# A change to a kernel

A Trainium2 kernel in raw Bass. Each change is traced through the code before it is run; then its result is given, and at the end why.

## The inputs

The reference program's inputs, by name, type and shape:

~~~text
L0_attn_x: float32 [4, 512, 128]
L0_attn_Wq: float32 [128, 128]
L0_attn_bq: float32 [128]
L0_attn_Wk: float32 [128, 128]
L0_attn_bk: float32 [128]
L0_attn_Wv: float32 [128, 128]
L0_attn_bv: float32 [128]
L0_ffn_W_enc: float32 [128, 256]
L0_ffn_b_enc: float32 [256]
L0_ffn_W_s2c: float32 [256, 64]
L0_ffn_b_s2c: float32 [64]
L0_ffn_Wr: float32 [64, 8]
L0_ffn_br: float32 [8]
L0_ffn_W1: float32 [8, 64, 128]
L0_ffn_b1: float32 [8, 128]
L0_ffn_W2: float32 [8, 128, 64]
L0_ffn_b2: float32 [8, 64]
L0_ffn_W_c2s: float32 [64, 256]
L0_ffn_b_c2s: float32 [256]
L0_ffn_W_dec: float32 [256, 128]
L0_ffn_b_dec: float32 [128]
L0_ffn_ln_g: float32 [128]
L0_ffn_ln_b: float32 [128]
~~~

## The kernel

This version passes the check below. Parts that the changes do not touch are left out, as marked.

~~~python
from contextlib import ExitStack
import concourse.bass as bass
from concourse import mybir
ALU = mybir.AluOpType
ACT = mybir.ActivationFunctionType
AX_X = mybir.AxisListType.X
F32 = mybir.dt.float32
BF16 = mybir.dt.bfloat16
U32 = mybir.dt.uint32
P = 128
EPS = 1e-5
WARM_UP = 6
def attention_moe_block(
    nc: bass.Bass,
    x, Wq, bq, Wk, bk, Wv, bv,
    W_enc, b_enc, W_s2c, b_s2c, Wr, br, W1, b1, W2, b2,
    W_c2s, b_c2s, W_dec, b_dec, ln_g, ln_b,
    out,
):
    B, S, D = x.shape
    H = W_enc.shape[1]
    M = W_s2c.shape[1]
    E = Wr.shape[1]
    EH = W1.shape[2]
    T = S // P
    TH = T // 2
    SH = S // 2
    HC = H // P
    assert D == P and EH == P and M == 64 and E == 8 and T * D == 512 and HC == 2
    SCALE = float(D) ** -0.5
    R_ENC, R_C2S, R_B1 = 0, HC, 2 * HC
    R_S2C = R_B1 + E
    ROWS = R_S2C + 1
    x_dram = x.rearrange("b (p t) d -> b p t d", t=T)
    out_dram = out.rearrange("b (p t) d -> b p t d", t=T)
    gates_dram = [nc.dram_tensor(f"gates{b}", [E, S], F32) for b in range(B)]
    with ExitStack() as ctx:
        def sb(name, shape, dt=F32):
            return ctx.enter_context(nc.sbuf_tensor(name, shape, dt))
        def psum(name, shape):
            return ctx.enter_context(nc.psum_tensor(name, shape, F32))
        def sem(name):
            return ctx.enter_context(nc.semaphore(name))
# ... lines 44 to 124 left out
        LN_X, LN_ATT, LN_MID, LN_DEC, LN_Z = range(5)
        HALVES = [(0, TH), (TH, T)]
        def parts(n, b):
            if n in (LN_ATT, LN_MID):
                return HALVES
            if n == LN_X:
                return HALVES if b < 2 else [(0, T)]
            if n == LN_DEC and b == 1:
                return HALVES
            return HALVES if b == B - 1 else [(0, T)]
        def parts_done(n, b, i):
            return sum(len(parts(n, k)) for k in range(b)) + i + 1
        stats = sb("stats", [P, 5, 2, T, 6])
        mean_var = sb("mean_var", [P, 5, 2, T, 2])
# ... lines 139 to 144 left out
        zeros = sb("zeros", [P, 4 * P], BF16)
        ps_s = psum("ps_s", [P, 2, S])
        ps_t = psum("ps_t", [P, S])
        ps_a = psum("ps_a", [P, S])
        ps_o = psum("ps_o", [P, 2, S])
        ps_c = psum("ps_c", [P, 2, S])
        def xnT_halves(b):
            return [(ps_a, 0, S)] if b else [(ps_a, 0, SH), (ps_t, SH, S)]
        def y_halves(b):
            return [(ps_a, 0, S)] if b else [(ps_o[:, 0], 0, SH), (ps_o[:, 1], SH, S)]
        def cont_bank(b):
            return ps_a if b else ps_t
        def attn_out(t):
            return ps_o[:, t // TH, t % TH * P:(t % TH + 1) * P]
        def enc_bank(b, c):
            return (ps_c if b == 0 else ps_o)[:, c]
        def logit_banks(b):
            return ps_c if b == 0 else ps_o
        HIDDEN_BANKS = [(ps_s, ps_c, ps_s, ps_c), (ps_s, ps_c, ps_o, ps_s), (ps_o, ps_s, ps_o, ps_s)]
        FETCHES = [(0, 1), (1, 2), (2, 4), (4, 6), (6, 8)]
        FETCH_OF = [j for j, (e0, e1) in enumerate(FETCHES) for _ in range(e0, e1)]
        def hidden_banks(b, e):
            banks = HIDDEN_BANKS[min(max(b - 1, 0), 2)][e // 2]
            return banks[:, :, e % 2 * SH:(e % 2 + 1) * SH]
        def spikes2_bank(b, h, c):
            return (ps_s if b == B - 1 and c else ps_c)[:, h, c * SH:(c + 1) * SH]
        def gates_bank(b):
            return ps_a if b == B - 1 else ps_c[:, 1]
        def token_halves(ap):
            return ap.rearrange("p (h s) -> p h s", h=2)
        def decoded_bank(b, t):
            if b == B - 1:
                return ps_a if t >= TH else ps_t
            if b == 0:
                return ps_a
            return ps_t if b == 1 and t < TH else ps_c[:, 0]
        def decoded(b, t):
            return decoded_bank(b, t)[:, t * P:(t + 1) * P]
        d_x = [[sem(f"d_x{b}{i}") for i in range(1 if b else 2)] for b in range(B)]
        d_qk = sem("d_qk")
        d_qk_bias = sem("d_qk_bias")
        d_wv = sem("d_wv")
        d_rows = sem("d_rows")
        d_enc = sem("d_enc")
        d_s2c = sem("d_s2c")
        d_router = sem("d_router")
        d_w1 = sem("d_w1")
        d_w2 = sem("d_w2")
        d_c2s = sem("d_c2s")
        d_dec = sem("d_dec")
        d_ln = sem("d_ln")
        d_gate_out = [sem(f"d_gate_out{b}") for b in range(B)]
        d_gate_in = [[sem(f"d_gate_in{i}{j}") for j in range(len(FETCHES))] for i in range(2)]
        d_out = sem("d_out")
        g_zero = sem("g_zero")
        g_const = sem("g_const")
        g_centre = sem("g_centre")
# ... lines 202 to 227 left out
        pe_moe = sem("pe_moe")
        pe_c2s = sem("pe_c2s")
        pe_dec = sem("pe_dec")
        a_warm = sem("a_warm")
# ... lines 232 to 244 left out
        a_moe = sem("a_moe")
        a_c2s = sem("a_c2s")
        a_dec_square = sem("a_dec_square")
        a_zn = sem("a_zn")
        v_zeros = sem("v_zeros")
# ... lines 250 to 269 left out
        v_gate = sem("v_gate")
        v_gated = sem("v_gated")
        v_z1 = sem("v_z1")
        v_z = sem("v_z")
        v_mean = sem("v_mean")
# ... lines 275 to 278 left out
        def _(sp):
            def row(vec, n=1):
                return vec.rearrange("(a d) -> a d", a=n)
            sp.dma_start(x_in[:, 0, 0:TH], x_dram[0, :, 0:TH]).then_inc(d_x[0][0], 16)
            sp.dma_start(x_in[:, 0, TH:T], x_dram[0, :, TH:T]).then_inc(d_x[0][1], 16)
            sp.dma_start(w_qkv[:, 2], Wv).then_inc(d_wv, 16)
            sp.dma_start(bv_row[:, :], row(bv)).then_inc(d_wv, 16)
            sp.dma_start(bias_rows[R_ENC:R_ENC + HC, :], row(b_enc, HC)).then_inc(d_rows, 16)
            sp.dma_start(bias_rows[R_C2S:R_C2S + HC, :], row(b_c2s, HC)).then_inc(d_rows, 16)
            sp.dma_start(bias_rows[R_B1:R_B1 + E, :], b1).then_inc(d_rows, 16)
            for half in range(2):
                sp.dma_start(bias_rows[R_S2C:R_S2C + 1, half * M:(half + 1) * M], row(b_s2c)).then_inc(d_rows, 16)
            sp.dma_start(x_in[:, 1], x_dram[1]).then_inc(d_x[1][0], 16)
            sp.dma_start(w_s2c_raw[:, :, :], W_s2c.rearrange("(c p) m -> p c m", p=P)).then_inc(d_s2c, 16)
            sp.dma_start(w_enc[:, :], W_enc).then_inc(d_enc, 16)
            for half in range(2):
                sp.dma_start(w_r[half * M:(half + 1) * M], Wr).then_inc(d_router, 16)
            sp.dma_start(br_all[:, :], br.partition_broadcast(P)).then_inc(d_router, 16)
            sp.dma_start(w2[:, :, :], W2.rearrange("e h m -> h e m")).then_inc(d_w2, 16)
            sp.dma_start(b2_rows[:, :], b2).then_inc(d_w2, 16)
            sp.dma_start(w_dec_raw[:, :, :], W_dec.rearrange("(c p) d -> p c d", p=P)).then_inc(d_dec, 16)
            sp.dma_start(b_dec_all[:, :], b_dec.partition_broadcast(P)).then_inc(d_dec, 16)
            for half in range(2):
                sp.dma_start(w1[half * M:(half + 1) * M], W1.rearrange("e m h -> m e h")).then_inc(d_w1, 16)
            sp.dma_start(x_in[:, 2], x_dram[2]).then_inc(d_x[2][0], 16)
            for half in range(2):
                sp.dma_start(w_c2s[half * M:(half + 1) * M], W_c2s).then_inc(d_c2s, 16)
            sp.dma_start(g_all[:, :], ln_g.partition_broadcast(P)).then_inc(d_ln, 16)
            sp.dma_start(b_all[:, :], ln_b.partition_broadcast(P)).then_inc(d_ln, 16)
            sp.dma_start(x_in[:, 3], x_dram[3]).then_inc(d_x[3][0], 16)
            def store(b, i):
                t0, t1 = parts(LN_Z, b)[i]
                if b == 1:
                    sp.wait_ge(g_out, 1)
                else:
                    sp.wait_ge(v_out, T * (b // 2) + t1 + (T if b == B - 1 else 0))
                sp.dma_start(out_dram[b, :, t0:t1], x_out[:, b, t0:t1]).then_inc(d_out, 16)
            for b in range(B):
                sp.wait_ge(d_gate_out[b], 16)
                if b >= 2:
                    sp.wait_ge(v_gated, E * (b - 1))
                for j, (e0, e1) in enumerate(FETCHES):
                    sp.dma_start(gate_all[:, b % 2, e0:e1],
                                 gates_dram[b].ap()[e0:e1].partition_broadcast(P)).then_inc(d_gate_in[b % 2][j], 16)
                if b == 2:
                    store(0, 0)
            store(1, 0)
            store(2, 0)
            for i in range(2):
                store(B - 1, i)
            sp.wait_ge(d_out, 16 * parts_done(LN_Z, B - 1, 1))
        @block.gpsimd
        def _(pool):
            nc.gpsimd.memset(ident[:, :], 0.0).then_inc(g_zero, 1)
            nc.gpsimd.memset(centre[:, :], -1.0 / P).then_inc(g_zero, 1)
            nc.gpsimd.memset(warm[:, :], 0.0).then_inc(g_warm, 1)
            nc.gpsimd.memset(minus_half[:, :], -0.5).then_inc(g_const, 1)
            pool.wait_ge(g_zero, 2)
            nc.gpsimd.affine_select(out=ident[:, :], in_=ident[:, :], compare_op=ALU.not_equal, fill=1.0, base=0,
                                    pattern=[[-1, P]], channel_multiplier=1).then_inc(g_const, 1)
            nc.gpsimd.affine_select(out=centre[:, :], in_=centre[:, :], compare_op=ALU.not_equal, fill=1.0 - 1.0 / P,
                                    base=0, pattern=[[-1, P]], channel_multiplier=1).then_inc(g_centre, 1)
            nc.gpsimd.memset(inv_row[:, :], 1.0 / P).then_inc(g_centre, 1)
            nc.gpsimd.memset(ones[:, :], 1.0).then_inc(g_ones, 1)
            def inverse_std(n, b, i):
                t0, t1 = parts(n, b)[i]
                part = (slice(None), n, b % 2, slice(t0, t1))
                pool.wait_ge(v_veps[n], parts_done(n, b, i))
                nc.gpsimd.tensor_tensor(rstd[part], var_eps[part], minus_half[:, t0:t1], ALU.pow).then_inc(g_rstd[n], 1)
            def minus_means(b):
                pool.wait_ge(g_rstd[LN_Z], b + 1)
                pool.wait_ge(v_mean, 1)
                nc.gpsimd.tensor_tensor(mean_rstd[:, b % 2], minus_mean[:, b % 2], rstd[:, LN_Z, b % 2],
                                        ALU.mult).then_inc(g_mean, 1)
            def z_add(b):
                pool.wait_ge(a_zn, T)
                nc.gpsimd.tensor_tensor(x_out[:, b], zn[:, b % 2], x_mid[:, b], ALU.add).then_inc(g_out, 1)
# ... lines 356 to 377 left out
            for m in (2, 3):
                for h in range(2):
                    inverse_std(LN_ATT, m, h)
                    inverse_std(LN_MID, m, h)
            inverse_std(LN_DEC, 0, 0)
            inverse_std(LN_Z, 0, 0)
            inverse_std(LN_DEC, 1, 0)
            inverse_std(LN_DEC, 1, 1)
            inverse_std(LN_Z, 1, 0)
            minus_means(1)
            z_add(1)
            inverse_std(LN_DEC, 2, 0)
            inverse_std(LN_Z, 2, 0)
            inverse_std(LN_DEC, B - 1, 0)
# ... lines 392 to 395 left out
        def _(act):
            def w_out():
                act.wait_ge(pe_wqk, 1)
                act.wait_ge(d_qk_bias, 32)
                for i in range(2):
                    nc.scalar.activation(w_qkT[:, i], ps_c[:, 0, i * D:(i + 1) * D], ACT.Identity,
                                         bias=b_qk[:, i:i + 1], scale=float(P)).then_inc(a_wqk, 1)
            def w_a_out():
                act.wait_ge(pe_wa, 1)
                nc.scalar.activation(w_a[:, :], ps_c[:, 1, 0:D], ACT.Identity, scale=SCALE / P ** 2).then_inc(a_wa, 1)
            def xnT_out(b, halves=(0, 1)):
                for i, (bank, s0, s1) in enumerate(xnT_halves(b)):
                    if i not in halves:
                        continue
                    act.wait_ge(pe_xnT, b + i + (b > 0) + 1)
                    if b == 0:
                        act.wait_ge(g_ones, 1)
                    nc.scalar.activation(xnT[:, b % 2, s0:s1], bank[:, s0:s1], ACT.Identity,
                                         bias=ones[:, 0:1]).then_inc(a_xnT, 1)
            def y_out(b):
                for i, (bank, s0, s1) in enumerate(y_halves(b)):
                    act.wait_ge(pe_y, b + i + (b > 0) + 1)
                    nc.scalar.activation(yT[:, b % 2, s0:s1], bank[:, s0:s1], ACT.Identity).then_inc(a_y, 1)
            def values_out(b):
                act.wait_ge(pe_v, b + 1)
                nc.scalar.activation(v[:, b % 2], (ps_a[:, :] if b else ps_o[:, 1]).rearrange("p (t d) -> p t d", t=T),
                                     ACT.Identity).then_inc(a_v, 1)
            def exps(b, t):
                act.wait_ge(v_max, T * b + t + 1)
                nc.scalar.activation(probs[:, b % 2, t], ps_s[:, t % 2], ACT.Exp, bias=neg_max[:, b % 2, t:t + 1],
                                     accum_out=prob_sum[:, b % 2, t:t + 1]).then_inc(a_exp, 1)
            def pT_out(b, t):
                act.wait_ge(pe_pT, T * b + t + 1)
                nc.scalar.activation(probsT[:, b % 2, t], ps_t[:, :].rearrange("p (k q) -> p k q", k=T),
                                     ACT.Identity).then_inc(a_pT, 1)
            def attn_squares(b, h):
                act.wait_ge(pe_o, 2 * b + h + 1)
                for t in range(TH * h, TH * (h + 1)):
                    nc.scalar.activation(squares[:, b % 2, t], attn_out(t), ACT.Square,
                                         accum_out=square_sum[:, b % 2, t:t + 1]).then_inc(a_square, 1)
            def hT_out(b):
                act.wait_ge(pe_hT, b + 1)
                nc.scalar.activation(hT[:, b % 2], ps_a[:, :], ACT.Identity).then_inc(a_hT, 1)
            def spike(b, c):
                act.wait_ge(pe_enc, HC * b + c + 1)
                nc.scalar.activation(spikes[:, b % 2, c], enc_bank(b, c), ACT.Tanh,
                                     bias=bias_half[:, c:c + 1], scale=0.5).then_inc(a_enc, 1)
            def cont_out(b):
                act.wait_ge(pe_cont, b + 1)
                if b == 0:
                    act.wait_ge(v_bcont, 1)
                nc.scalar.activation(cont[:, b % 2], cont_bank(b)[:, 0:SH], ACT.Identity, bias=b_cont[:, :]).then_inc(a_cont, 1)
            def second_exp(b):
                act.wait_ge(v_diff, b + 1)
                nc.scalar.activation(e2[:, b % 2], top_diff[:, b % 2], ACT.Exp).then_inc(a_e2, 1)
            def gate_out(b):
                act.wait_ge(pe_gT, b + 1)
                if b == 0:
                    act.wait_ge(g_zero_rows, 4)
                if b >= 2:
                    act.wait_ge(d_gate_out[b - 2], 16)
                nc.scalar.activation(gateT[0:E, b % 2], gates_bank(b)[0:E], ACT.Identity).then_inc(a_gT, 1)
                act.wait_ge(a_gT, b + 1)
                act.dma_start(gates_dram[b].ap(), gateT[0:E, b % 2]).then_inc(d_gate_out[b], 16)
            def moe_out(b):
                act.wait_ge(pe_moe, b + 1)
                nc.scalar.activation(moeT[:, b % 2], ps_t[:, 0:SH], ACT.Identity).then_inc(a_moe, 1)
            def spike2(b, c):
                act.wait_ge(pe_c2s, b + 1)
                nc.scalar.activation(spikes2[:, b % 2, c].rearrange("p (h s) -> p h s", h=2),
                                     ps_c[:, :, c * SH:(c + 1) * SH], ACT.Tanh,
                                     bias=bias_half[:, HC + c:HC + c + 1], scale=0.5).then_inc(a_c2s, 1)
            def spike2_last(h, c):
                b = B - 1
                act.wait_ge(pe_c2s, b + c + 1)
                nc.scalar.activation(spikes2[:, b % 2, c, h * SH:(h + 1) * SH], spikes2_bank(b, h, c),
                                     ACT.Tanh, bias=bias_half[:, HC + c:HC + c + 1], scale=0.5).then_inc(a_c2s, 1)
            def dec_square(b, i):
                if b == B - 1:
                    act.wait_ge(pe_dec, parts_done(LN_DEC, b, i))
                else:
                    act.wait_ge(v_z1, parts_done(LN_DEC, b, i))
                for t in range(*parts(LN_DEC, b)[i]):
                    nc.scalar.activation(dec_squares[:, b % 2, t], decoded(b, t), ACT.Square,
                                         accum_out=dec_square_sum[:, b % 2, t:t + 1]).then_inc(a_dec_square, 1)
            def z_norm(b):
                act.wait_ge(g_mean, 1)
                act.wait_ge(g_rstd[LN_Z], b + 1)
                for t in range(T):
                    nc.scalar.activation(zn[:, b % 2, t], z[:, b % 2, t], ACT.Identity, bias=mean_rstd[:, b % 2, t:t + 1],
                                         scale=rstd[:, LN_Z, b % 2, t:t + 1]).then_inc(a_zn, 1)
            def z_centre(h):
                act.wait_ge(v_mean, h + 2)
                for t in range(*HALVES[h]):
                    nc.scalar.activation(zn[:, (B - 1) % 2, t], z[:, (B - 1) % 2, t], ACT.Identity,
                                         bias=minus_mean[:, (B - 1) % 2, t:t + 1]).then_inc(a_zn, 1)
            for i, weight in enumerate((Wq, Wk)):
# ... lines 493 to 600 left out
        def _(pe):
            def fold_qk():
                pe.wait_ge(g_centre, 2)
                pe.wait_ge(d_qk, 32)
                for i in range(2):
                    mm = nc.tensor.matmul(ps_c[:, 0, i * D:(i + 1) * D], w_qkv[:, i], centre[:, :],
                                          start=True, stop=True)
                mm.then_inc(pe_wqk, 1)
            def fold_v():
                pe.wait_ge(d_wv, 32)
                nc.tensor.matmul(ps_s[:, 1, 0:D], centre[:, :], w_qkv[:, 2], start=True, stop=False)
            def fold_bv():
                nc.tensor.matmul(ps_s[:, 1, 0:D], inv_row[:, :], bv_row[:, :], start=False, stop=True).then_inc(pe_wv, 1)
            def fold_a():
                pe.wait_ge(a_wqk, 2)
                nc.tensor.matmul(ps_c[:, 1, 0:D], w_qkT[:, 0], w_qkT[:, 1], start=True, stop=True).then_inc(pe_wa, 1)
            def warm_up(count):
                for _ in range(count):
                    nc.tensor.matmul(ps_t[:, :], zeros[:, 0:P], zeros[:, :], start=True, stop=True)
# ... lines 620 to 633 left out
            def project_y(b):
                if b == 0:
                    pe.wait_ge(a_wa, 1)
                for i, (bank, s0, s1) in enumerate(y_halves(b)):
                    pe.wait_ge(a_xnT, b + i + (b > 0) + 1)
                    nc.tensor.matmul(bank[:, s0:s1], w_a[:, :], xnT[:, b % 2, s0:s1],
                                     start=True, stop=True).then_inc(pe_y, 1)
            def project_v(b):
                if b == 0:
                    pe.wait_ge(v_wv, 3)
                    pe.wait_ge(a_y, 2)
                else:
                    pe.wait_ge(a_y, b + 2)
                for t in range(T):
                    mm = nc.tensor.matmul((ps_a if b else ps_o[:, 1])[:, t * P:(t + 1) * P],
                                          xnT[:, b % 2, t * P:(t + 1) * P], wv[:, :], start=True, stop=True)
                mm.then_inc(pe_v, 1)
            def scores(b, t):
                if b == 0 and t == 0:
                    pe.wait_ge(a_xnT, 2)
                if b == 0:
                    pe.wait_ge(a_y, t // TH + 1)
                elif t == 0:
                    pe.wait_ge(a_y, b + 2)
                if b == 0 and t == 1:
                    pe.wait_ge(v_wv, 3)
                if b == B - 1 and t < 2:
                    pe.wait_ge(v_gated, 6)
                elif T * b + t >= 2:
                    pe.wait_ge(a_exp, T * b + t - 1)
                nc.tensor.matmul(ps_s[:, t % 2], yT[:, b % 2, t * P:(t + 1) * P], xnT[:, b % 2],
                                 start=True, stop=True).then_inc(pe_s, 1)
            def turn_probs(b, t):
                pe.wait_ge(a_exp, T * b + t + 1)
                if T * b + t >= 1:
                    pe.wait_ge(a_pT, T * b + t)
                if t == 0 and b == 2:
                    pe.wait_ge(a_cont, 1)
                if t == 0 and b == B - 1:
                    pe.wait_ge(a_moe, 1)
                for k in range(T):
                    mm = nc.tensor.transpose(ps_t[:, k * P:(k + 1) * P], probs[:, b % 2, t, k * P:(k + 1) * P],
                                             ident[:, :])
                mm.then_inc(pe_pT, 1)
            def attend(b, t):
# ... lines 679 to 681 left out
                if b >= 1 and t % TH == 0:
                    pe.wait_ge(v_mid, T * (b - 1) + t + TH)
                if b == B - 1 and t == 0:
                    pe.wait_ge(v_logit, B - 2)
# ... lines 686 to 690 left out
            def turn_h(b):
                pe.wait_ge(v_hn, T * (b + 1))
                if b < 2:
                    pe.wait_ge(a_v, b + 2)
                elif b == 2:
                    pe.wait_ge(a_cont, b)
                else:
                    pe.wait_ge(v_z1, 1)
                    pe.wait_ge(a_dec_square, T)
                for t in range(T):
                    mm = nc.tensor.transpose(ps_a[:, t * P:(t + 1) * P], hn[:, b % 2, t], ident[:, :])
                mm.then_inc(pe_hT, 1)
            def encode(b, c):
                pe.wait_ge(a_hT, b + 1)
                if c == 0:
                    if b == 0:
                        pe.wait_ge(d_enc, 16)
                        pe.wait_ge(v_bdec, 1)
                        pe.wait_ge(v_b2, 1)
                    elif b < B - 1:
                        pe.wait_ge(v_mid, T * (b + 2))
                    else:
# ... lines 713 to 715 left out
            def to_cont(b):
                if b == 0:
                    pe.wait_ge(a_pT, 2 * T)
                elif b == 1:
                    pe.wait_ge(a_v, B)
                else:
# ... lines 722 to 729 left out
            def route(b):
                pe.wait_ge(a_cont, b + 1)
                if b == 0:
                    pe.wait_ge(d_router, 48)
                for u in range(TH):
                    for h in range(2):
                        half = slice(h * M, (h + 1) * M)
                        mm = nc.tensor.matmul(logit_banks(b)[:, h, u * E:(u + 1) * E],
                                              cont[half, b % 2, u * P:(u + 1) * P], w_r[half, :], start=True, stop=True)
                mm.then_inc(pe_logit, 1)
            def turn_gates(b):
                pe.wait_ge(v_gate, 9 * (b + 1))
                if b == 1 or b == 2:
                    pe.wait_ge(a_c2s, HC * b)
                for t in range(T):
                    mm = nc.tensor.transpose(gates_bank(b)[0:E, t * P:(t + 1) * P], gate[:, b % 2, t], ident[:, :])
                mm.then_inc(pe_gT, 1)
            def hidden_pair(b, p):
                if b == 0 and p == 0:
                    pe.wait_ge(d_w1, 32)
                if b < 2:
                    if p == 1:
                        pe.wait_ge(a_gT, b + 1)
                    if p >= 2:
                        pe.wait_ge(v_gated, E * b + 2 * (p - 1))
                elif b == 2:
                    if p == 0:
                        pe.wait_ge(v_gated, E + 6)
                    elif p == 1:
                        pe.wait_ge(a_gT, b + 1)
                        pe.wait_ge(v_z1, parts_done(LN_DEC, 1, 1))
                        pe.wait_ge(a_dec_square, T * b)
                    elif p == 2:
                        pe.wait_ge(v_logit, B)
                    else:
                        pe.wait_ge(v_gated, E * b + 2)
                else:
                    pe.wait_ge(v_gated, (E * 2 + 6, E * 3, E * 3 + 2, E * 3 + 4)[p])
                for e in range(2 * p, 2 * p + 2):
                    for h in range(2):
                        half = slice(h * M, (h + 1) * M)
                        mm = nc.tensor.matmul(hidden_banks(b, e)[:, h], w1[half, e], cont[half, b % 2],
                                              start=True, stop=True)
                mm.then_inc(pe_h, 1)
            def expert_biases(b):
                pe.wait_ge(a_gT, b + 1)
                if b == 0:
                    pe.wait_ge(v_b2, 1)
                    pe.wait_ge(d_w2, 32)
                if b + 2 < B:
                    pe.wait_ge(a_pT, T * (b + 3))
                elif b == 2:
                    pe.wait_ge(v_z1, parts_done(LN_DEC, 1, 0))
                    pe.wait_ge(a_dec_square, T + TH)
                else:
                    pe.wait_ge(a_moe, b)
                for h in range(2):
                    nc.tensor.matmul(ps_t[h * M:(h + 1) * M, 0:SH], b2_plus[:, :], gateT[:, b % 2, h * SH:(h + 1) * SH],
                                     start=True, stop=False)
            def expert_out(b, e):
                pe.wait_ge(v_gated, E * b + e + 1)
                for h in range(2):
                    mm = nc.tensor.matmul(ps_t[h * M:(h + 1) * M, 0:SH], w2[:, e], gated[:, e, h * SH:(h + 1) * SH],
                                          start=False, stop=(e == E - 1))
                if e == E - 1:
                    mm.then_inc(pe_moe, 1)
            def to_spikes(b):
                pe.wait_ge(a_moe, b + 1)
                if b == 0:
                    pe.wait_ge(d_c2s, 32)
                if b == B - 1:
                    pe.wait_ge(v_z1, parts_done(LN_DEC, b - 1, 0))
                    pe.wait_ge(a_dec_square, T * b)
                for c in range(HC):
                    for h in range(2):
                        half = slice(h * M, (h + 1) * M)
                        mm = nc.tensor.matmul(spikes2_bank(b, h, c), w_c2s[half, c * P:(c + 1) * P],
                                              moeT[half, b % 2], start=True, stop=True)
                    if b == B - 1 or c == HC - 1:
                        mm.then_inc(pe_c2s, 1)
            def decode_bias(b, t0, t1):
                nc.tensor.matmul(decoded_bank(b, t0)[:, t0 * P:t1 * P].rearrange("p (t d) -> p t d", d=D),
                                 ones_bf[:, :], b_dec_stack[:, :].unsqueeze(1).to_broadcast([P, t1 - t0, D]),
                                 start=True, stop=False)
            def decode_last(h):
                b = B - 1
                t0, t1 = HALVES[h]
                decode_bias(b, t0, t1)
                for c in range(HC):
                    pe.wait_ge(a_c2s, HC * b + HC * h + c + 1)
                    for t in range(t0, t1):
                        mm = nc.tensor.matmul(decoded(b, t), spikes2[:, b % 2, c, t * P:(t + 1) * P], w_dec[:, c],
                                              start=False, stop=(c == HC - 1 and t == t1 - 1))
                mm.then_inc(pe_dec, 1)
            def decode(b, t):
                if b == 0 and t == 0:
                    pe.wait_ge(v_bdec, 7)
                if t == 0:
                    pe.wait_ge(a_c2s, HC * (b + 1))
                if b == 0 and t == 0:
                    pe.wait_ge(a_hT, 3)
                last = any(t == t1 - 1 for _, t1 in parts(LN_DEC, b))
                for t0, t1 in parts(LN_DEC, b):
                    if t == t0:
                        decode_bias(b, t0, t1)
                for c in range(HC):
                    mm = nc.tensor.matmul(decoded(b, t), spikes2[:, b % 2, c, t * P:(t + 1) * P], w_dec[:, c],
                                          start=False, stop=(last and c == HC - 1))
                if last:
                    mm.then_inc(pe_dec, 1)
# ... lines 840 to 851 left out
            pe.wait_ge(d_rows, 16 * 5)
            nc.tensor.transpose(ps_c[:, 0, 0:ROWS], bias_rows[:, :], ident[0:ROWS, 0:ROWS]).then_inc(pe_bias, 1)
            turn_probs(0, 0)
            scores(0, 2)
# ... lines 856 to 863 left out
            for h in range(2):
                for c in range(HC):
                    mm = nc.tensor.matmul(ps_c[h * M:(h + 1) * M, 1, 0:1], w_s2c[:, c], ones[:, 0:1],
                                          start=(c == 0), stop=(c == HC - 1))
            mm.then_inc(pe_bcont, 1)
# ... lines 869 to 880 left out
            for c in range(HC):
                mm = nc.tensor.matmul(ps_c[:, 0, 0:D], ones[:, :], w_dec[:, c], start=(c == 0), stop=(c == HC - 1))
            mm.then_inc(pe_bdec, 1)
            scores(1, 3)
# ... lines 885 to 905 left out
            for b in range(2):
# ... lines 907 to 922 left out
                else:
                    decode(b - 1, 0)
                    decode(b - 1, 1)
                attend(m, 2)
                turn_probs(m, 3)
                if more:
                    project_y(m + 1)
                else:
                    decode(b - 1, 2)
                    decode(b - 1, 3)
                attend(m, 3)
                if more:
                    project_v(m + 1)
                hidden_pair(b, 0)
                hidden_pair(b, 1)
                expert_biases(b)
                for e in range(4):
                    expert_out(b, e)
                hidden_pair(b, 2)
                hidden_pair(b, 3)
# ... lines 943 to 949 left out
                for e in range(4, E):
                    expert_out(b, e)
                to_cont(n)
                to_spikes(b)
# ... lines 954 to 957 left out
            turn_gates(2)
            decode(1, 0)
            decode(1, 1)
            to_cont(3)
            decode(1, 2)
            decode(1, 3)
            route(3)
            hidden_pair(2, 2)
            hidden_pair(2, 1)
            expert_biases(2)
            turn_gates(3)
            expert_out(2, 0)
            expert_out(2, 1)
            hidden_pair(2, 3)
            for e in range(2, 6):
                expert_out(2, e)
            hidden_pair(3, 0)
            expert_out(2, 6)
            expert_out(2, 7)
            hidden_pair(3, 1)
            to_spikes(2)
            hidden_pair(3, 2)
            hidden_pair(3, 3)
            for t in range(T):
                decode(2, t)
            expert_biases(3)
            for e in range(E):
                expert_out(3, e)
            to_spikes(3)
            for h in range(2):
                decode_last(h)
        @block.vector
        def _(dve):
            def statistics(n, b, i, source):
                t0, t1 = parts(n, b)[i]
                part = slice(t0, t1)
                for t in range(t0, t1):
                    nc.vector.bn_stats(stats[:, n, b % 2, t], source(t)).then_inc(v_stats[n], 1)
                for t in range(t0, t1):
                    dve.wait_ge(v_stats[n], T * b + t + 1)
                    nc.vector.bn_aggr(mean_var[:, n, b % 2, t], stats[:, n, b % 2, t]).then_inc(v_mv[n], 1)
                dve.wait_ge(v_mv[n], T * b + t1)
                nc.vector.tensor_scalar(var_eps[:, n, b % 2, part], mean_var[:, n, b % 2, part, 1], EPS, None,
                                        ALU.add).then_inc(v_veps[n], 1)
            def normed(n, b, i, source, result, done):
                t0, t1 = parts(n, b)[i]
                dve.wait_ge(g_rstd[n], parts_done(n, b, i))
                for t in range(t0, t1):
                    nc.vector.tensor_scalar(result(t), source(t), mean_var[:, n, b % 2, t, 0:1], inv(n, b, t),
                                            ALU.subtract, ALU.mult).then_inc(done, 1)
            def inv(n, b, t):
                return rstd[:, n, b % 2, t:t + 1]
            def x_stats(b, i=0):
                dve.wait_ge(d_x[b][0 if b else i], 16)
                statistics(LN_X, b, i, lambda t: x_in[:, b, t])
            def x_norm(b):
                for i in range(len(parts(LN_X, b))):
                    normed(LN_X, b, i, lambda t: x_in[:, b, t], lambda t: xn[:, b % 2, t], v_xn)
            def row_max(b, t):
                dve.wait_ge(pe_s, T * b + t + 1)
                nc.vector.tensor_reduce(neg_max[:, b % 2, t:t + 1], ps_s[:, t % 2], AX_X, ALU.max,
                                        negate=True).then_inc(v_max, 1)
            def attn_var(b, h):
                dve.wait_ge(a_exp, T * b + TH * (h + 1))
                part = slice(TH * h, TH * (h + 1))
                nc.vector.scalar_tensor_tensor(eps_term[:, b % 2, part], prob_sum[:, b % 2, part], EPS,
                                               prob_sum[:, b % 2, part], ALU.mult, ALU.mult).then_inc(v_epst, 1)
                dve.wait_ge(v_epst, 2 * b + h + 1)
                dve.wait_ge(a_square, T * b + TH * (h + 1))
                nc.vector.scalar_tensor_tensor(var_eps[:, LN_ATT, b % 2, part], square_sum[:, b % 2, part], 1.0 / D,
                                               eps_term[:, b % 2, part], ALU.mult,
                                               ALU.add).then_inc(v_veps[LN_ATT], 1)
            def mid_stats(b, h):
                dve.wait_ge(g_rstd[LN_ATT], parts_done(LN_ATT, b, h))
                for t in range(TH * h, TH * (h + 1)):
                    nc.vector.scalar_tensor_tensor(x_mid[:, b, t], attn_out(t), inv(LN_ATT, b, t), x_in[:, b, t],
                                                   ALU.mult, ALU.add).then_inc(v_mid, 1)
                dve.wait_ge(v_mid, T * b + TH * (h + 1))
                statistics(LN_MID, b, h, lambda t: x_mid[:, b, t])
            def mid_norm(b, h):
                normed(LN_MID, b, h, lambda t: x_mid[:, b, t], lambda t: hn[:, b % 2, t], v_hn)
# ... lines 1039 to 1053 left out
            def router_index(b):
                i = b % 2
                for t in range(T):
                    nc.vector.max_index(top_no[:, i, t], top[:, i, t], logits[:, i, t]).then_inc(v_topno, 1)
            def router_gates(b):
                i = b % 2
                def wide(w):
                    return w[:, i].unsqueeze(2).to_broadcast([P, T, E])
                count = 9 * b
                if b == 0:
# ... lines 1064 to 1073 left out
                dve.wait_ge(v_gate, count + 4)
                nc.vector.tensor_tensor(w_second[:, i], e2[:, i], w_first[:, i], ALU.mult).then_inc(v_gate, 1)
                nc.vector.tensor_tensor(pick1[:, i], pick1[:, i], wide(w_first), ALU.mult).then_inc(v_gate, 1)
                dve.wait_ge(v_gate, count + 5)
                nc.vector.tensor_tensor(pick2[:, i], pick2[:, i], wide(w_second), ALU.mult).then_inc(v_gate, 1)
                dve.wait_ge(v_gate, count + 7)
                nc.vector.tensor_tensor(gate[:, i], pick1[:, i], pick2[:, i], ALU.add).then_inc(v_gate, 2)
            def gate_hidden(b, e):
                pair = (0, 2, 1, 3)[e // 2] if b == 2 else e // 2
                dve.wait_ge(pe_h, E // 2 * b + pair + 1)
                dve.wait_ge(d_gate_in[b % 2][FETCH_OF[e]], 16 * (b // 2 + 1))
                if e == 0 and b >= 1:
                    dve.wait_ge(pe_moe, b)
                nc.vector.scalar_tensor_tensor(token_halves(gated[:, e]), hidden_banks(b, e), b1_minus[:, e:e + 1],
                                               token_halves(gate_all[:, b % 2, e]),
                                               ALU.max, ALU.mult).then_inc(v_gated, 1)
            def dec_scale(b, i):
                t0, t1 = parts(LN_DEC, b)[i]
                if b == B - 1:
                    dve.wait_ge(a_dec_square, T * b + t1)
                else:
                    dve.wait_ge(pe_dec, parts_done(LN_DEC, b, i))
                if b == 0:
                    dve.wait_ge(d_ln, 32)
                nc.vector.tensor_tensor(z1[:, b % 2, t0:t1],
                                        decoded_bank(b, t0)[:, t0 * P:t1 * P].rearrange("p (t d) -> p t d", d=D),
                                        g_all[:, :].unsqueeze(1).to_broadcast([P, t1 - t0, D]),
                                        ALU.mult).then_inc(v_z1, 1)
            def dec_var(b, i):
                t0, t1 = parts(LN_DEC, b)[i]
                dve.wait_ge(a_dec_square, T * b + t1)
                nc.vector.tensor_scalar(var_eps[:, LN_DEC, b % 2, t0:t1], dec_square_sum[:, b % 2, t0:t1], 1.0 / D, EPS,
                                        ALU.mult, ALU.add).then_inc(v_veps[LN_DEC], 1)
            def z_scale(b, i):
                t0, t1 = parts(LN_Z, b)[i]
                decoded_part = [end for _, end in parts(LN_DEC, b)].index(t1)
                dve.wait_ge(g_rstd[LN_DEC], parts_done(LN_DEC, b, decoded_part))
                dve.wait_ge(v_z1, parts_done(LN_DEC, b, decoded_part))
                for t in range(t0, t1):
                    nc.vector.scalar_tensor_tensor(z[:, b % 2, t], z1[:, b % 2, t], inv(LN_DEC, b, t), b_all[:, :],
                                                   ALU.mult, ALU.add).then_inc(v_z, 1)
            def z_stats(b, i):
                dve.wait_ge(v_z, T * b + parts(LN_Z, b)[i][1])
                statistics(LN_Z, b, i, lambda t: z[:, b % 2, t])
            def z_means(b, i):
                t0, t1 = parts(LN_Z, b)[i]
                nc.vector.tensor_scalar(minus_mean[:, b % 2, t0:t1], mean_var[:, LN_Z, b % 2, t0:t1, 0], -1.0, None,
                                        ALU.mult).then_inc(v_mean, 1)
            def z_centre(b):
                for t in range(T):
                    nc.vector.tensor_scalar(zn[:, b % 2, t], z[:, b % 2, t], mean_var[:, LN_Z, b % 2, t, 0:1], None,
                                            ALU.subtract).then_inc(v_zn, 1)
            def z_add(b, i):
                dve.wait_ge(g_rstd[LN_Z], parts_done(LN_Z, b, i))
                for t in range(*parts(LN_Z, b)[i]):
                    if b < B - 1:
                        dve.wait_ge(v_zn, T * (b // 2) + t + 1)
                    else:
                        dve.wait_ge(a_zn, T + t + 1)
                    nc.vector.scalar_tensor_tensor(x_out[:, b, t], zn[:, b % 2, t], inv(LN_Z, b, t),
                                                   x_mid[:, b, t], ALU.mult, ALU.add).then_inc(v_out, 1)
# ... lines 1135 to 1138 left out
            dve.wait_ge(pe_wv, 1)
            nc.vector.bn_stats(wv_stats[:, :], ps_s[:, 1, 0:D]).then_inc(v_wv, 1)
            dve.wait_ge(v_wv, 1)
            nc.vector.bn_aggr(wv_mean[:, :], wv_stats[:, :]).then_inc(v_wv, 1)
            dve.wait_ge(v_wv, 2)
            nc.vector.tensor_scalar(wv[:, :], ps_s[:, 1, 0:D], wv_mean[:, 0:1], None, ALU.subtract).then_inc(v_wv, 1)
            x_stats(1, 0)
            row_max(0, 0)
# ... lines 1147 to 1149 left out
            dve.wait_ge(pe_bias, 1)
            nc.vector.tensor_copy(bias_cols[:, :], ps_c[:, 0, 0:ROWS]).then_inc(v_bias, 1)
            dve.wait_ge(v_bias, 1)
            nc.vector.tensor_scalar(bias_half[:, 0:HC], bias_cols[:, R_ENC:R_ENC + HC], 0.5, None,
# ... lines 1154 to 1174 left out
            dve.wait_ge(pe_bcont, 1)
            nc.vector.tensor_tensor(b_cont[:, :], ps_c[:, 1, 0:1], bias_cols[:, R_S2C:R_S2C + 1], ALU.add).then_inc(
                v_bcont, 1)
            dve.wait_ge(g_zero_rows, 1)
# ... lines 1179 to 1193 left out
            dve.wait_ge(g_zero_rows, 3)
            nc.vector.tensor_tensor(b2_plus[0:E, :], ps_c[0:E, 1, 0:M], b2_rows[:, :], ALU.add).then_inc(v_b2, 1)
            x_norm(2)
            mid_stats(1, 0)
# ... lines 1198 to 1225 left out
            for e in range(4):
                gate_hidden(0, e)
            mid_stats(2, 1)
            gate_hidden(0, 4)
            gate_hidden(0, 5)
            mid_norm(2, 1)
            gate_hidden(0, 6)
            gate_hidden(0, 7)
            row_max(3, 0)
            row_max(3, 1)
# ... lines 1236 to 1242 left out
            dec_scale(0, 0)
            gate_hidden(1, 0)
            attn_var(3, 1)
            for e in range(1, 4):
                gate_hidden(1, e)
            mid_stats(3, 1)
            mid_norm(3, 0)
            gate_hidden(1, 4)
            gate_hidden(1, 5)
            mid_norm(3, 1)
            gate_hidden(1, 6)
            gate_hidden(1, 7)
            dec_var(0, 0)
            z_scale(0, 0)
            z_stats(0, 0)
            router_top(2)
            router_index(2)
            router_gates(2)
            z_centre(0)
            z_add(0, 0)
            dec_scale(1, 0)
            dec_scale(1, 1)
            router_top(3)
            router_index(3)
            router_gates(3)
            for e in range(6):
                gate_hidden(2, e)
            dec_var(1, 0)
            dec_var(1, 1)
            gate_hidden(2, 6)
            gate_hidden(2, 7)
            z_scale(1, 0)
            for e in range(4):
                gate_hidden(3, e)
            z_stats(1, 0)
            z_means(1, 0)
            for e in range(4, E):
                gate_hidden(3, e)
            dec_scale(2, 0)
            dec_var(2, 0)
            z_scale(2, 0)
            z_stats(2, 0)
            z_centre(2)
            z_add(2, 0)
            dec_var(B - 1, 0)
            dec_scale(B - 1, 0)
            dec_var(B - 1, 1)
            z_scale(B - 1, 0)
            z_stats(B - 1, 0)
            z_means(B - 1, 0)
            dec_scale(B - 1, 1)
            z_scale(B - 1, 1)
            z_stats(B - 1, 1)
            z_means(B - 1, 1)
            z_add(B - 1, 0)
            z_add(B - 1, 1)
_INS = ["L0_attn_x", "L0_attn_Wq", "L0_attn_bq", "L0_attn_Wk", "L0_attn_bk", "L0_attn_Wv", "L0_attn_bv",
        "L0_ffn_W_enc", "L0_ffn_b_enc", "L0_ffn_W_s2c", "L0_ffn_b_s2c", "L0_ffn_Wr", "L0_ffn_br", "L0_ffn_W1",
        "L0_ffn_b1", "L0_ffn_W2", "L0_ffn_b2", "L0_ffn_W_c2s", "L0_ffn_b_c2s", "L0_ffn_W_dec", "L0_ffn_b_dec",
        "L0_ffn_ln_g", "L0_ffn_ln_b"]
def kernel(**inputs):
# ... lines 1304 to 1309 left out
    for name in _INS:
        a = _np.ascontiguousarray(inputs[name])
        arrays[f"in_{name}"] = a
        args.append(nc.dram_tensor(f"in_{name}", a.shape, _mybir.dt.from_np(a.dtype), kind="ExternalInput").ap())
    shape = tuple(inputs["L0_attn_x"].shape)
    args.append(nc.dram_tensor("out", shape, _mybir.dt.float32, kind="ExternalOutput").ap())
    attention_moe_block(nc, *args)
    r = _run(nc, [arrays], core_ids=[0])
    return r.results[0]["out"]
~~~

## The check

Each version is built for the chip and then run in the instruction-level simulator with its race detector on. The run must end, and the outputs must be finite and agree with the reference within bounds. A version can fail by a data race, a semaphore race, a deadlock, NaN or inf, wrong values, a read of memory that it has not written, or a refusal by the build. The simulator fills memory that was never written with NaN and refuses most reads of bytes that still belong to an earlier tile.

## Change 1, to the kernel above

~~~diff
--- before.py
+++ after.py
@@ -160,7 +160,7 @@
             return (ps_c if b == 0 else ps_o)[:, c]
         def logit_banks(b):
             return ps_c if b == 0 else ps_o
-        HIDDEN_BANKS = [(ps_s, ps_c, ps_s, ps_c), (ps_s, ps_c, ps_o, ps_s), (ps_o, ps_s, ps_o, ps_s)]
+        HIDDEN_BANKS = [(ps_s, ps_c, ps_s, ps_c), (ps_s, ps_c, ps_o, ps_s), (ps_o, ps_s, ps_c, ps_o)]
         FETCHES = [(0, 1), (1, 2), (2, 4), (4, 6), (6, 8)]
         FETCH_OF = [j for j, (e0, e1) in enumerate(FETCHES) for _ in range(e0, e1)]
         def hidden_banks(b, e):
@@ -174,12 +174,14 @@
             return ap.rearrange("p (h s) -> p h s", h=2)
         def decoded_bank(b, t):
             if b == B - 1:
-                return ps_a if t >= TH else ps_t
-            if b == 0:
+                return ps_o[:, 0] if t >= TH else ps_t
+            if b != 1:
                 return ps_a
-            return ps_t if b == 1 and t < TH else ps_c[:, 0]
+            return ps_t if t < TH else ps_c[:, 0]
         def decoded(b, t):
             return decoded_bank(b, t)[:, t * P:(t + 1) * P]
+        def c2s_done(b, c):
+            return b + 1 if b < 2 else 2 + HC * (b - 2) + c + 1
         d_x = [[sem(f"d_x{b}{i}") for i in range(1 if b else 2)] for b in range(B)]
         d_qk = sem("d_qk")
         d_qk_bias = sem("d_qk_bias")
@@ -320,8 +322,7 @@
                 for j, (e0, e1) in enumerate(FETCHES):
                     sp.dma_start(gate_all[:, b % 2, e0:e1],
                                  gates_dram[b].ap()[e0:e1].partition_broadcast(P)).then_inc(d_gate_in[b % 2][j], 16)
-                if b == 2:
-                    store(0, 0)
+            store(0, 0)
             store(1, 0)
             store(2, 0)
             for i in range(2):
@@ -461,17 +462,17 @@
                 act.wait_ge(pe_moe, b + 1)
                 nc.scalar.activation(moeT[:, b % 2], ps_t[:, 0:SH], ACT.Identity).then_inc(a_moe, 1)
             def spike2(b, c):
-                act.wait_ge(pe_c2s, b + 1)
+                act.wait_ge(pe_c2s, c2s_done(b, c))
                 nc.scalar.activation(spikes2[:, b % 2, c].rearrange("p (h s) -> p h s", h=2),
                                      ps_c[:, :, c * SH:(c + 1) * SH], ACT.Tanh,
                                      bias=bias_half[:, HC + c:HC + c + 1], scale=0.5).then_inc(a_c2s, 1)
             def spike2_last(h, c):
                 b = B - 1
-                act.wait_ge(pe_c2s, b + c + 1)
+                act.wait_ge(pe_c2s, c2s_done(b, c))
                 nc.scalar.activation(spikes2[:, b % 2, c, h * SH:(h + 1) * SH], spikes2_bank(b, h, c),
                                      ACT.Tanh, bias=bias_half[:, HC + c:HC + c + 1], scale=0.5).then_inc(a_c2s, 1)
             def dec_square(b, i):
-                if b == B - 1:
+                if b >= 2:
                     act.wait_ge(pe_dec, parts_done(LN_DEC, b, i))
                 else:
                     act.wait_ge(v_z1, parts_done(LN_DEC, b, i))
@@ -763,8 +764,10 @@
                         pe.wait_ge(v_logit, B)
                     else:
                         pe.wait_ge(v_gated, E * b + 2)
+                elif p == 2:
+                    pe.wait_ge(a_c2s, HC * b)
                 else:
-                    pe.wait_ge(v_gated, (E * 2 + 6, E * 3, E * 3 + 2, E * 3 + 4)[p])
+                    pe.wait_ge(v_gated, {0: E * 2 + 6, 1: E * 3, 3: E * 3 + 2}[p])
                 for e in range(2 * p, 2 * p + 2):
                     for h in range(2):
                         half = slice(h * M, (h + 1) * M)
@@ -797,26 +800,22 @@
                 pe.wait_ge(a_moe, b + 1)
                 if b == 0:
                     pe.wait_ge(d_c2s, 32)
-                if b == B - 1:
-                    pe.wait_ge(v_z1, parts_done(LN_DEC, b - 1, 0))
-                    pe.wait_ge(a_dec_square, T * b)
                 for c in range(HC):
                     for h in range(2):
                         half = slice(h * M, (h + 1) * M)
                         mm = nc.tensor.matmul(spikes2_bank(b, h, c), w_c2s[half, c * P:(c + 1) * P],
                                               moeT[half, b % 2], start=True, stop=True)
-                    if b == B - 1 or c == HC - 1:
+                    if b >= 2 or c == HC - 1:
                         mm.then_inc(pe_c2s, 1)
             def decode_bias(b, t0, t1):
                 nc.tensor.matmul(decoded_bank(b, t0)[:, t0 * P:t1 * P].rearrange("p (t d) -> p t d", d=D),
                                  ones_bf[:, :], b_dec_stack[:, :].unsqueeze(1).to_broadcast([P, t1 - t0, D]),
                                  start=True, stop=False)
-            def decode_last(h):
-                b = B - 1
-                t0, t1 = HALVES[h]
+            def decode_part(b, i):
+                t0, t1 = parts(LN_DEC, b)[i]
                 decode_bias(b, t0, t1)
                 for c in range(HC):
-                    pe.wait_ge(a_c2s, HC * b + HC * h + c + 1)
+                    pe.wait_ge(a_c2s, HC * b + HC * i + c + 1)
                     for t in range(t0, t1):
                         mm = nc.tensor.matmul(decoded(b, t), spikes2[:, b % 2, c, t * P:(t + 1) * P], w_dec[:, c],
                                               start=False, stop=(c == HC - 1 and t == t1 - 1))
@@ -976,16 +975,17 @@
             expert_out(2, 7)
             hidden_pair(3, 1)
             to_spikes(2)
+            expert_biases(3)
+            decode_part(2, 0)
             hidden_pair(3, 2)
+            expert_out(3, 0)
+            expert_out(3, 1)
             hidden_pair(3, 3)
-            for t in range(T):
-                decode(2, t)
-            expert_biases(3)
-            for e in range(E):
+            for e in range(2, E):
                 expert_out(3, e)
             to_spikes(3)
             for h in range(2):
-                decode_last(h)
+                decode_part(3, h)
         @block.vector
         def _(dve):
             def statistics(n, b, i, source):
@@ -1089,7 +1089,7 @@
                                                ALU.max, ALU.mult).then_inc(v_gated, 1)
             def dec_scale(b, i):
                 t0, t1 = parts(LN_DEC, b)[i]
-                if b == B - 1:
+                if b >= 2:
                     dve.wait_ge(a_dec_square, T * b + t1)
                 else:
                     dve.wait_ge(pe_dec, parts_done(LN_DEC, b, i))
@@ -1272,14 +1272,13 @@
             gate_hidden(2, 6)
             gate_hidden(2, 7)
             z_scale(1, 0)
-            for e in range(4):
-                gate_hidden(3, e)
             z_stats(1, 0)
             z_means(1, 0)
-            for e in range(4, E):
+            for e in range(E):
                 gate_hidden(3, e)
+                if e == 5:
+                    dec_var(2, 0)
             dec_scale(2, 0)
-            dec_var(2, 0)
             z_scale(2, 0)
             z_stats(2, 0)
             z_centre(2)
~~~

### Trace

1. The diff, in order:
   - `HIDDEN_BANKS` for b = 3 becomes ps_o, ps_s, ps_c, ps_o.
   - `decoded_bank`: b = 2 moves from ps_c[:, 0] to ps_a; the upper half of b = 3 moves from ps_a to ps_o[:, 0].
   - New `c2s_done` gives thresholds on pe_c2s.
   - SP: `store(0, 0)` moves behind the b = 3 fetches.
   - ACT: `spike2` and `spike2_last` wait by `c2s_done`; `dec_square` waits on pe_dec for b >= 2.
   - PE: `hidden_pair(3, 2)` waits on a_c2s and pair 3 on v_gated 26. `to_spikes` loses two waits and increments pe_c2s per c for b >= 2. `decode_last` becomes `decode_part`. The tail is reordered.
   - DVE: `dec_scale` waits on a_dec_square for b >= 2; `dec_var(2, 0)` moves behind `gate_hidden(3, 5)`; `z_stats(1, 0)` and `z_means(1, 0)` move ahead of the b = 3 gates.

2. Hidden banks of b = 3.
   - Pair 0 in ps_o follows pair (2, 2). `v_gated >= 22` covers its last read, e = 5.
   - Pair 1 in ps_s follows (2, 3), covered by 24.
   - Pair 2 in ps_c follows `to_spikes(2)`. `pe.wait_ge(a_c2s, HC * b)` is 6, and the increments of `spike2` reach 2, 4, 6 for b = 0, 1, 2, so both reads of ps_c are complete.
   - Pair 3 in ps_o follows pair 0, and 26 = 3·8 + 2 is exactly e = 0, 1 of b = 3. E * 3 + 2 = 26 agrees.
   - The pe_h order is still pairs 0, 1, 2, 3, which `gate_hidden` expects as 13 to 16.

3. Decode of b = 2 in ps_a. `decode_bias(2, 0, 4)` writes 512 columns before any a_c2s wait. Who used ps_a last? `turn_gates(3)` wrote it through `gates_bank(3)`, and `gate_out(3)` read it. `expert_biases(3)`, earlier on PE, has `pe.wait_ge(a_gT, b + 1)` = 4, so the read is complete. The c loop waits for 4 + 0 + 1 = 5, then 6. One start covers the bank and the later matmuls accumulate. pe_dec reaches 1, then 3, then 4; `parts_done(LN_DEC, 2, 0)` = 1 + 2 + 0 + 1 = 4. ACT reads after 4, and DVE reads after a_dec_square = 12, so the two readers of ps_a do not overlap.

4. Decode of b = 3. Part 0 uses ps_t[:, 0:256], whose MoE sum was read under a_moe = 4, waited in `to_spikes(3)`. Part 1 uses ps_o[:, 0] columns 256:512. Its last readers are `gate_hidden(3, 6)` and `(3, 7)`, and `expert_out(3, 7)` waits for v_gated 32. The waits are a_c2s 7, 8 and then 9, 10, matching the four `spike2_last` increments.

5. `expert_biases(3)` now precedes the decode of b = 2. It writes ps_t after `a_moe >= 3`, the completed read of the b = 2 sum. The decode between it and `expert_out(3, 0)` is in ps_a, so its start flag does not touch the has_written bits of ps_t. This place holds.

6. The removed waits in `to_spikes(3)` guarded ps_c against readers of the b = 2 decode. That decode has left ps_c. The newer user, hidden pair (3, 2), is read by e = 4, 5, covered by v_gated 32. ps_s pair (3, 1) is covered too. The removal is sound.

7. pe_c2s counts. b = 0 gives 1, b = 1 gives 2, b = 2 gives 3 (c = 0) and 4 (c = 1), b = 3 gives 5 and 6. `c2s_done(2, 0)` = 3, `(2, 1)` = 4, `(3, 0)` = 5, `(3, 1)` = 6. All numbers agree.

8. What does the earlier release at 3 allow? For b = 2, PE issues:
   - c = 0: `spikes2_bank(2, h, 0)` = ps_c[:, h, 0:256] for h = 0, 1, then pe_c2s = 3.
   - c = 1: `spikes2_bank(2, h, 1)` = ps_c[:, h, 256:512] for h = 0, 1, then pe_c2s = 4.

   `spikes2_bank` is unchanged: `(ps_s if b == B - 1 and c else ps_c)`. Only b = 3 sends c = 1 to other banks. ps_c[:, 0] and ps_c[:, 1] are each 512 fp32, one 2 KiB bank.

   ACT in `spike2(2, 0)` waits for 3 and reads `ps_c[:, :, 0:256]`, both banks, all partitions. No wait stands between the c = 0 and c = 1 matmuls on PE, so the c = 1 writes to both banks run while ACT reads them. The columns are disjoint, but is that enough? The Trainium skill's PSUM page says no: two engines on one bank and quadrant at once raise PSUM_COLLISION even at disjoint columns, and readers may get wrong data. Before the change, b = 2 incremented only after c = 1, so this overlap was closed. Nothing else orders the pair, since `spike2(2, 0)` waits on nothing after pe_c2s = 3.

9. The same question for b = 3: c = 0 is in ps_c and c = 1 in ps_s. `spike2_last(h, 0)` reads ps_c while PE writes ps_s, different banks. Clean.

10. Could a hang come first? `dec_var(2, 0)` waits for a_dec_square 12 before `gate_hidden(3, 6)`. `dec_square(2, 0)` needs pe_dec = 4, which needs a_c2s 6 and no gate above e = 5. A cycle would arise only if ACT runs `moe_out(3)` ahead of `dec_square(2, 0)`. The ACT call order is left out, so this stays open. In any case the c = 0 and c = 1 accesses of step 8 come earlier on both engines.

11. SP: b = 3 fetches wait for d_gate_out[3] and v_gated 16, then `store(0, 0)` waits for v_out 4. x_out[:, 0] has its own slot, and five stores still meet 16·5. DVE: z_stats(1, 0) reads z after v_z 8, written by the preceding `z_scale(1, 0)`. Both close.

12. Weighing: the counts, new banks and removed waits hold. The unordered ACT read of ps_c against PE's c = 1 writes in the same banks for b = 2 is present on every schedule as a missing order. The possible hang rests on unseen lines and would be met later. The forecast is a PSUM bank conflict reported as a data race.

Verdict before the run: it fails with a data race (chance of passing: 12 in 100).

### Result

The version failed with a data race.

~~~text
PsumBankConflict: PSUM bank conflict (core 0): Activation READ(ps_c) and the earlier PE WRITE(ps_c) both use PSUM bank 6, partitions 0-31, and nothing orders them: the earlier instruction is PE instruction #419 and engine Activation is only synchronized with PE instructions through #418.
Prior Instruction I-1122 :  PE Matmult out=[dt.float32@ps_c_set+256:[[1024, 128], [1, 256]]] in=[dt.float32@moeT_set:[[512, 64], [1, 256]], dt.float32@w_c2s_set+128:[[256, 64], [1, 128]]] start_tensor_calc=True stop_tensor_calc=True tile_size=(64, 128) tile_position=(0, 0) 
Current Instruction I-437 : ACT Activation wait:S[pe_c2s]>=3 out=[dt.float32@spikes2_set:[[2048, 128], [1, 512]]] in=[dt.float32@ps_c_set:[[1024, 128], [512, 2], [1, 256]], dt.float32@bias_half_set+2:[[4, 128], [1, 1]], 0.5, 0] func=ActivationFunctionType.Tanh  update:S[a_c2s]++1
~~~

## Trying a fix

Step 8 found this fault. The message's ACT Tanh with `wait:S[pe_c2s]>=3` is `spike2(2, 0)`; PE instruction #419, writing at `ps_c_set+256`, is a c = 1 matmul in bank 6, and ACT is synchronized only through #418. A repair must make both b = 2 reads wait for 4.

~~~diff
--- before.py
+++ after.py
@@ -182,4 +182,6 @@
             return decoded_bank(b, t)[:, t * P:(t + 1) * P]
         def c2s_done(b, c):
+            if b == 2:
+                return 2 + HC
             return b + 1 if b < 2 else 2 + HC * (b - 2) + c + 1
         d_x = [[sem(f"d_x{b}{i}") for i in range(1 if b else 2)] for b in range(B)]
~~~

Both reads for b = 2 now wait for 4, after the last c = 1 matmul, while b = 3 keeps 5 and 6 with its c = 1 results in ps_s. PE issues c = 1 without waiting on ACT, so the higher threshold adds no cycle. The remaining risk is a hidden deadlock: `dec_var(2, 0)` waits for a_dec_square 12 before `gate_hidden(3, 6)`, and the left-out ACT order decides whether `moe_out(3)` stands ahead of `dec_square(2, 0)`. A pass is still more likely. Chance of passing: 74 in 100.

The patched version passed the check.

The run confirms that waiting for 4 orders the b = 2 reads after c = 1, and that the feared deadlock does not occur; nothing was run on a chip. The patch cures the fault and gives up only the overlap of `spike2(2, 0)` with c = 1. "must make both" is too strong: `spike2(2, 1)` already waited for 4, and another place to mend is the increment condition in `to_spikes`, with its thresholds renumbered.

## Why change 1 failed

The deciding rule is in the message and the Trainium skill's PSUM page: accesses by two engines to one bank and quadrant must be ordered, whatever the columns. In the passing kernel, `if b == B - 1 or c == HC - 1` gave b = 2 one increment, after c = 1.

By that page a chip would be harmed too: an overlap raises PSUM_COLLISION and can return wrong data to the reader. Not run on a chip.

The trace in hindsight. Step 8 decided it. Step 7 checked only the counts, which do agree. Step 9 rightly cleared b = 3.

Step 10 rested on the left-out ACT call order and left a hang open. The patched version keeps `dec_var(2, 0)` behind `gate_hidden(3, 5)` and ends its run, so no such hang exists there.

To carry over. When a change raises a semaphore earlier so that another engine's PSUM access can start sooner, check whether any access after the increment touches the same PSUM bank and quadrant with nothing else ordering the two. Matching counts and disjoint columns do not order them.
